# A change to a kernel

A Trainium2 kernel in raw Bass for eight cores. Each change is traced through the code before it is run; then its result is given, and at the end why.

## The inputs

From the reference program:

~~~python
kernel_name = 'mk_seq_preln_d1_jaxref_4096_05d227'
def setup_inputs(seed: int = 0):
    np.random.seed(seed)
    _w = jnp.asarray
    def _L0_attn_setup():
        import jax, jax.numpy as jnp
        import numpy as np
        DIM = 4096
        N_HEADS = 32
        HEAD_DIM = DIM // N_HEADS
        key = jax.random.key(seed)
        k0, k1, k2, k3, k4 = jax.random.split(key, 5)
        B, T = (2, 2048)
        x = jax.random.normal(k0, (B, T, DIM), dtype=jnp.float32)
        s = 1.0 / np.sqrt(DIM)
        wq = jax.random.normal(k1, (DIM, DIM), dtype=jnp.float32) * s
        wk = jax.random.normal(k2, (DIM, HEAD_DIM), dtype=jnp.float32) * s
        wv = jax.random.normal(k3, (DIM, HEAD_DIM), dtype=jnp.float32) * s
        wo = jax.random.normal(k4, (DIM, DIM), dtype=jnp.float32) * s
        return {'x': x, 'wq': wq, 'wk': wk, 'wv': wv, 'wo': wo}
    _L0_attn_in = _L0_attn_setup()
    def _L0_ffn_setup():
        import jax, jax.numpy as jnp
        import numpy as np
        B, S, D, O, E, R = (2, 4096, 4096, 4096, 8, 16)
        TOP_K = 2
        SCALING = 32.0 / 16.0
        key = jax.random.key(seed)
        k = jax.random.split(key, 6)
        x = jax.random.normal(k[0], (B, S, D), dtype=jnp.float32)
        W_base = jax.random.normal(k[1], (O, D), dtype=jnp.float32) * 0.02
        b_base = jax.random.normal(k[2], (O,), dtype=jnp.float32) * 0.02
        W_router = jax.random.normal(k[3], (E, D), dtype=jnp.float32) * 0.01
        lora_A = jax.random.normal(k[4], (E, R, D), dtype=jnp.float32) * (1.0 / np.sqrt(D))
        lora_B = jax.random.normal(k[5], (E, O, R), dtype=jnp.float32) * 0.02
        return {'x': x, 'W_base': W_base, 'b_base': b_base, 'W_router': W_router, 'lora_A': lora_A, 'lora_B': lora_B}
    _L0_ffn_in = _L0_ffn_setup()
    _d = {
        "L0_attn_x": _L0_attn_in["x"],
        "L0_attn_wq": _L0_attn_in["wq"],
        "L0_attn_wk": _L0_attn_in["wk"],
        "L0_attn_wv": _L0_attn_in["wv"],
        "L0_attn_wo": _L0_attn_in["wo"],
        "L0_ffn_W_base": _L0_ffn_in["W_base"],
        "L0_ffn_b_base": _L0_ffn_in["b_base"],
        "L0_ffn_W_router": _L0_ffn_in["W_router"],
        "L0_ffn_lora_A": _L0_ffn_in["lora_A"],
        "L0_ffn_lora_B": _L0_ffn_in["lora_B"],
    }
    _x0 = _d["L0_attn_x"]
    _d["L0_attn_x"] = jax.random.normal(jax.random.fold_in(jax.random.key(seed), 1), (1, 8192, 4096), dtype=_x0.dtype)
    del _x0
    return _d
~~~

## The kernel

This version passes the check below. Parts that the changes do not touch are left out, as marked.

~~~python
import contextlib
import numpy as np
import ml_dtypes
import concourse.bass as bass
import concourse.mybir as mybir
from concourse.bass_utils import run_bass_kernel_spmd
from concourse.alu_op_type import AluOpType as OP
F32 = mybir.dt.float32
BF16 = mybir.dt.bfloat16
AF = mybir.ActivationFunctionType
bf = ml_dtypes.bfloat16
D = 4096
T = 8192
NCHUNK = 32
NGROUP = 16
NEARLY = 8
NENT = 64
SCALE = 1.0 / float(np.sqrt(128.0))
SHIFT = -10.0
MASKED = -30000.0
NU = 8
EPS = 1e-5
NB = 4
NL = 5
LOW, HIGH = range(0, 4), range(4, 8)
UNITS = ([(s, tt) for s in range(6) for tt in range(8)]
# ... lines 27 to 29 left out
UNIT_OF = {u: n for n, u in enumerate(UNITS)}
FINAL_UNIT = [max(n for n, u in enumerate(UNITS) if u[0] == s) for s in range(16)]
QUARTER_UNIT = [UNIT_OF[(7, 3)] - 1 + (10 * k) // 16 for k in range(16)] + [
    UNIT_OF[(8, 0)] + (3 * k) // 4 for k in range(16)]
QUARTERS_AT = {n: [k for k in range(32) if QUARTER_UNIT[k] == n] for n in QUARTER_UNIT}
ROUTER_AT = {QUARTER_UNIT[4 * tt + 3] + 1: tt for tt in range(8)}
EXPERT_AT = {QUARTER_UNIT[4 * tt + 3] + 2: tt for tt in range(8)}
def n_batches(e):
    return e // 2 + 1
FIRST_BATCH = [sum(n_batches(x) for x in range(e)) for e in range(NENT + 1)]
NBATCH = FIRST_BATCH[NENT]
BATCHES = [(e, [j for j in (2 * b, 2 * b + 1) if j <= e]) for e in range(NENT) for b in range(n_batches(e))]
POS = [sum(2 * ((n_batches(x) + 1) // 2) for x in range(e)) + i for e in range(NENT) for i in range(n_batches(e))]
AT_POS = {p: b for b, p in enumerate(POS)}
def before_in_slot(b):
    p = POS[b] - NU
    while p >= 0 and p not in AT_POS:
        p -= NU
    return AT_POS.get(p)
def sums_of(e):
    n, first = (e + 1) // 4, FIRST_BATCH[e]
    parts = max(1, (n + 3) // 4)
    out = []
    for i in range(parts):
        size = n // parts + (i < n % parts)
        rest = (e + 1) % 4 if i == parts - 1 else 0
        out.append((e, first, size, rest >= 2, rest % 2 == 1))
        first += 2 * size
    return out
SUMS = [x for e in range(NENT) for x in sums_of(e)]
SUMS_BY = [sum(1 for x in SUMS if x[0] < e) for e in range(NENT + 1)]
def last_batch(k):
    e, first, size, pair, single = SUMS[k]
    return first + 2 * size + pair + single - 1
STEPS = [(k, i) for k in range(len(SUMS)) for i in range(1, max(SUMS[k][2], 1) + 1)]
def is_end(n):
    k, i = STEPS[n]
    return i == max(SUMS[k][2], 1)
END_STEP = {STEPS[n][0]: n for n in range(len(STEPS)) if is_end(n)}
STEP_OF = {}
# ... lines 70 to 74 left out
def sum_ticks():
    add, den, inv = [], [], []
    for n, (k, i) in enumerate(STEPS):
        e, first = SUMS[k][0], SUMS[k][1]
        if not is_end(n):
            add.append(first + 2 * i + 1)
            continue
        slack = 5 if e >= 12 else 3
        a = max(last_batch(k), den[k - NRED] if k >= NRED else 0)
        add.append(a)
        d = max(a + slack, den[-1] + 1 if k else 0)
        if k == SUMS_BY[e] and e >= 1:
            d = max(d, inv[e - 1][0] + (3 if e >= 12 else 1))
        den.append(d)
        if k == SUMS_BY[e + 1] - 1:
            inv.append((d, d + 1) if e >= 12 else (d, d))
            assert e + 2 >= NENT or inv[e][1] <= FIRST_BATCH[e + 2] + 1
    for b in range(NBATCH):
        old = before_in_slot(b)
        assert old is None or add[STEP_OF[old]] < b
    assert add == sorted(add)
    return add, den, inv
NRED = 4
ADD_TICK, DEN_TICK, INV_TICK = sum_ticks()
WINDOW = 117
WINDOW_0 = 12
SQUARES_AT = {1 + 4 * part: part for part in range(8)}
STAT_AT = {4 + 4 * part: part for part in range(8)}
STAT_COPY_AT, MEAN_AT, MEAN_COPY_AT, MEAN_SQUARE_AT, VARIANCE_AT = 33, 35, 36, 38, 40
KEY_AT = {43 + c: c for c in range(NCHUNK)}
INVERSE_AT, SCALED_MEAN_AT, KEYS_AT = 44, 47, 75
VALUE_AT = {77 + c: c for c in range(NCHUNK)}
VALUES_AT, TRANSPOSES_AT, VALUE_COPY_AT = 109, 112, 113
def late_tick(tick):
    return NEARLY + (tick - WINDOW_0) // WINDOW, (tick - WINDOW_0) % WINDOW
HALVES = [(0, 0), (1, 0), (0, 1), (1, 1)] + [(ot, hh) for ot in range(2, 32) for hh in range(2)]
LAST_HALF = {ot: i for i, (ot, hh) in enumerate(HALVES)}
EARLY_QUARTER = {2 + (29 * j) // 16: j for j in range(4 * NEARLY)}
# ... lines 113 to 124 left out
def build_nc():
    nc = bass.Bass("TRN2", target_bir_lowering=False)
    xown = nc.dram_tensor("xown", [1024, D], F32, kind="ExternalInput").ap()
    xt = nc.dram_tensor("xt", [NGROUP, 128, NCHUNK * 512], F32, kind="ExternalInput").ap()
    wqh = nc.dram_tensor("wqh", [32, 128, D], F32, kind="ExternalInput").ap()
    wkvh = nc.dram_tensor("wkvh", [128, NCHUNK * 256], F32, kind="ExternalInput").ap()
    woh = nc.dram_tensor("woh", [8, 128, NCHUNK * 512], F32, kind="ExternalInput").ap()
    wbh = nc.dram_tensor("wbh", [8, 128, NCHUNK * 512], F32, kind="ExternalInput").ap()
    bbase = nc.dram_tensor("bbase", [1, D], F32, kind="ExternalInput").ap()
    wra_in = nc.dram_tensor("wra", [128, NCHUNK * 136], F32, kind="ExternalInput").ap()
    bflat = nc.dram_tensor("bflat", [128, D], F32, kind="ExternalInput").ap()
    ident_in = nc.dram_tensor("identc", [128, 128], BF16, kind="ExternalInput").ap()
    diag_in = nc.dram_tensor("diagc", [128, 512], BF16, kind="ExternalInput").ap()
    pad_in = nc.dram_tensor("padc", [128, 512], BF16, kind="ExternalInput").ap()
    sel_in = nc.dram_tensor("selc", [128, 256], F32, kind="ExternalInput").ap()
    out_d = nc.dram_tensor("out", [1024, D], F32, kind="ExternalOutput").ap()
    x2scr = nc.dram_tensor("x2scr", [1024, D], F32).ap()
    held = contextlib.ExitStack()
    def left(stack, name, shape, dtype):
        return stack.enter_context(nc.sbuf_tensor(name, shape, dtype, side="left"))
    def right(stack, name, shape, dtype):
        return stack.enter_context(nc.sbuf_tensor(name, shape, dtype, side="right"))
    with held:
# ... lines 148 to 151 left out
        ones = left(held, "ones", [128, 128], BF16)
        eps_t = left(held, "epst", [128, 1], F32)
        shift = left(held, "shift", [128, 1], F32)
# ... lines 155 to 162 left out
        KV = left(held, "KV", [128, 16384], BF16)
# ... lines 164 to 176 left out
        p3 = contextlib.ExitStack()
        uring = right(p3, "uring", [128, NU * 1024], BF16)
        red = [right(p3, f"red{i}", [128, 512], BF16) for i in range(NRED)]
        sinv = right(p3, "sinv", [128, 512], F32)
        inv16 = right(p3, "inv16", [128, 16], F32)
        p3.close()
        pk.close()
        p4 = contextlib.ExitStack()
# ... lines 185 to 219 left out
        def wkv_early(c, v):
            base = 4096 if c < 16 else 12288 - 4096
            return KV[:, base + c * 256 + v * 128:base + c * 256 + (v + 1) * 128]
        def wkv_late(c, v):
            return xnT[:, 24576 + c * 256 + v * 128:24576 + c * 256 + (v + 1) * 128]
        def key_tile(j):
            return KV[:, j * 128:(j + 1) * 128]
        def value_tile(j):
            return KV[:, 8192 + j * 128:8192 + (j + 1) * 128]
        def u_t(b, n, at=0):
            s = (POS[b] % NU) * 1024 + at * 512
            return uring[:, s:s + n * 512]
        big = [held.enter_context(nc.psum_tensor(f"big{i}", [128, 1024], F32)) for i in range(2)]
        bank = [held.enter_context(nc.psum_tensor(f"bank{i}", [128, 512], F32)) for i in range(4)]
        qps = [big[0][:, 0:512], big[0][:, 512:1024]]
        kps = [big[1][:, 0:512], big[1][:, 512:1024]]
        vps = [bank[0][:], bank[1][:]]
        ppv = vps
        den = bank[2][:]
        kvb = bank[3][:]
        ptx = [p[:].bitcast(BF16) for p in bank]
        yps = [big[0][:, 0:512], big[0][:, 512:1024], big[1][:, 0:512], big[1][:, 512:1024]]
        ptq = [bank[0][:].bitcast(BF16), bank[1][:].bitcast(BF16)]
        pr = bank[2][:, 0:136]
        pth = bank[3][:, 0:64].bitcast(BF16)
        def stat_bank(g):
            return den if g < NEARLY else kvb
        def k_bank(g):
            return kps[g % 2] if g < NEARLY else kvb
        def v_bank(g):
            return vps[g % 2] if g < NEARLY else kvb
# ... lines 251 to 254 left out
        def sem(name):
            return semstack.enter_context(nc.semaphore(f"sem_{name}"))
        with semstack:
# ... lines 258 to 270 left out
            d_mm, d_var, a_lnk, a_rsk, d_mr = (sem(n) for n in ("d_mm", "d_var", "a_lnk", "a_rsk", "d_mr"))
            p_k, d_kr, d_k, p_v, d_vr, d_v, p_vt, a_vt = (
                sem(n) for n in ("p_k", "d_kr", "d_k", "p_v", "d_vr", "d_v", "p_vt", "a_vt"))
            p_sc, a_exp, p_pv, d_t, d_red, p_den, d_rec, d_ri, d_rb, d_raw = (
                sem(n) for n in ("p_sc", "a_exp", "p_pv", "d_t", "d_red", "p_den", "d_rec", "d_ri", "d_rb", "d_raw"))
            c_w = [sem(f"c_w{i}") for i in range(3)]
            c_res = [sem(f"c_res{i}") for i in range(2)]
            c_sum = [sem(f"c_sum{i}") for i in range(2)]
# ... lines 279 to 286 left out
            def after_setup(e):
                e.wait_ge(c_setup, 16)
                e.wait_ge(g_const, 4)
            def after_attention(e):
                e.wait_ge(p_pv, NBATCH)
                e.wait_ge(p_den, len(SUMS))
                e.wait_ge(d_raw, NENT)
                e.wait_ge(a_vt, NGROUP)
            def stored(e, s, tt):
                n = UNIT_OF[(s, tt)]
                e.wait_ge(c_sum[n % 2], 16 * (n // 2 + 1))
            def pe(t):
                after_setup(t)
                def own_quarter(n):
                    tt, q = n // 4, n % 4
                    if q == 0:
                        t.wait_ge(a_ap, tt + 1)
                    if n >= 4:
                        e, m = (a_te, d_te)[n % 2], n // 2 - 1
                        t.wait_ge(e, m)
                    for c in range(8):
                        ins = t.transpose(ptx[n % 4][:, c * 128:(c + 1) * 128],
                                          xnb[tt % 2][:, (8 * q + c) * 128:(8 * q + c + 1) * 128], ident[:])
                    ins.then_inc(p_tx, 1)
                def weight_sums():
                    t.wait_ge(c_wkv, 32)
                    for v in range(2):
                        for c in range(NCHUNK):
                            ins = t.matmul(kvb[:, v:v + 1], wkv_early(c, v), ones[:, 0:1],
                                           start=(c == 0), stop=(c == NCHUNK - 1))
                    ins.then_inc(p_S, 1)
                def stat_part(g, part, xs):
                    t.wait_ge(d_sq, 8 * (g - NEARLY) + part + 1)
# ... lines 320 to 345 left out
                def mean_square(g):
                    if g >= NEARLY:
                        t.wait_ge(a_mu, g + 1)
                        t.matmul(stat_bank(g), sel[:, 128:256], kA[:], start=True, stop=True).then_inc(p_ex, 1)
                        return
                    t.wait_ge(d_as, 32 * (g + 1))
                    if g >= 1:
                        t.wait_ge(d_var, g)
                    t.matmul(stat_bank(g), mean_w, kC[:], start=True, stop=True).then_inc(p_ex, 1)
                def value_transposes(g):
                    t.wait_ge(d_v, g + 1)
                    for i in range(4):
                        ins = t.transpose(kvb.bitcast(BF16)[:, i * 128:(i + 1) * 128],
                                          vT[:, i * 128:(i + 1) * 128], ident[:])
                    ins.then_inc(p_vt, 1)
# ... lines 361 to 413 left out
                def late_part(tick):
                    g, o = late_tick(tick)
                    if not NEARLY <= g < NGROUP:
                        return
                    if o in STAT_AT:
                        part = STAT_AT[o]
                        jq = 4 * (g - NEARLY) + part // 2
                        t.wait_ge(c_xl[jq % NL], 16 * (jq // NL + 1))
                        if part == 0:
                            t.wait_ge(a_vt, g)
                        stat_part(g, part, xl[jq % NL])
                    if o == MEAN_AT:
                        mean(g)
                    if o == MEAN_SQUARE_AT:
                        mean_square(g)
                    if o in KEY_AT:
                        c = KEY_AT[o]
                        if c == 0:
                            t.wait_ge(c_wkvl, 16)
                            t.wait_ge(d_var, g + 1)
                        jq = 4 * (g - NEARLY) + c // 8
                        ins = t.matmul(kvb, wkv_late(c, 0), xl[jq % NL][:, (c % 8) * 512:(c % 8 + 1) * 512],
                                       start=(c == 0), stop=(c == NCHUNK - 1))
                        if c == NCHUNK - 1:
                            ins.then_inc(p_k, 1)
                    if o in VALUE_AT:
                        c = VALUE_AT[o]
                        if c == 0:
                            t.wait_ge(d_kr, g + 1)
                        jq = 4 * (g - NEARLY) + c // 8
                        ins = t.matmul(kvb, wkv_late(c, 1), xl[jq % NL][:, (c % 8) * 512:(c % 8 + 1) * 512],
                                       start=(c == 0), stop=(c == NCHUNK - 1))
                        if c % 8 == 7:
                            ins.then_inc(p_vq, 1)
                    if o == TRANSPOSES_AT:
                        value_transposes(g)
                def scores(b):
                    e, tiles = BATCHES[b]
                    if b == 0:
                        t.wait_ge(a_q, 64)
                        t.wait_ge(c_mask, 32)
                    if b == 1:
                        t.wait_ge(d_k, NEARLY)
                    if b >= 2:
                        t.wait_ge(a_exp, b - 1)
                    if e % 4 == 0 and e in tiles:
                        t.wait_ge(d_k, e // 4 + 1)
                        t.wait_ge(a_vt, e // 4 + 1)
                    for i, j in enumerate(tiles):
                        to = big[b % 2][:, i * 512:(i + 1) * 512]
                        masks = [m for m, on in ((padneg, j == 0), (diagneg, j == e)) if on]
                        ins = t.matmul(to, key_tile(j), qr[:, 4096 + e * 512:4096 + (e + 1) * 512],
                                       start=True, stop=not masks)
                        for m in masks:
                            ins = t.matmul(to, ident[:], m[:], start=False, stop=m is masks[-1])
                    ins.then_inc(p_sc, 1)
                def weighted(b):
                    e, tiles = BATCHES[b]
                    t.wait_ge(a_exp, b + 1)
                    if b == FIRST_BATCH[e] and e >= 2:
                        t.wait_ge(d_raw, e - 1)
                    if b == 0:
                        t.wait_ge(d_v, NEARLY)
                    for i, j in enumerate(tiles):
                        ins = t.matmul(ppv[e % 2], value_tile(j), u_t(b, 1, i),
                                       start=(j == 0), stop=(j == e))
                    ins.then_inc(p_pv, 1)
                def denominators(k):
                    e = SUMS[k][0]
                    t.wait_ge(d_red, END_STEP[k] + 1)
                    if k == SUMS_BY[e] and e >= 1:
                        t.wait_ge(d_rec, e)
                    if k == 0:
                        t.wait_ge(d_var, NEARLY)
                    t.matmul(den, ones[:], red[k % NRED][:], start=(k == SUMS_BY[e]),
                             stop=(k == SUMS_BY[e + 1] - 1)).then_inc(p_den, 1)
                done = 0
                for b in range(NBATCH + 4):
                    if b < NBATCH:
                        scores(b)
                    if 2 <= b < NBATCH + 2:
                        weighted(b - 2)
                    while done < len(SUMS) and DEN_TICK[done] <= b:
                        denominators(done)
                        done += 1
                    if b < NBATCH:
                        late_part(b)
                while done < len(SUMS):
                    denominators(done)
                    done += 1
                def quarter(n):
                    t.wait_ge(a_ap2, n + 1)
                    if n >= 2:
                        t.wait_ge(d_te2, n - 1)
                    for c in range(8):
                        ins = t.transpose(ptq[n % 2][:, c * 128:(c + 1) * 128],
                                          xn2q[n % 2][:, c * 128:(c + 1) * 128], ident[:])
                    ins.then_inc(p_tx2, 1)
                def router(tt):
                    if tt == 0:
                        t.wait_ge(c_wra, 16)
                    t.wait_ge(d_te2, 4 * tt + 4)
                    if tt >= 1:
                        t.wait_ge(a_lgx, tt)
                        t.wait_ge(d_hw, tt)
                    for c in range(NCHUNK):
                        ins = t.matmul(pr, raw3[:, tt, c * 128:(c + 1) * 128], wra3[:, c, :],
                                       start=(c == 0), stop=(c == NCHUNK - 1))
                    ins.then_inc(p_r, 1)
                def expert_transpose(tt):
                    t.wait_ge(d_hw, tt + 1)
                    if tt >= 1:
                        t.wait_ge(a_ht, tt)
                    t.transpose(pth, hw[:], ident[:]).then_inc(p_ht, 1)
                t.wait_ge(a_exp, NBATCH)
                for n, (s, tt) in enumerate(UNITS):
                    for k in QUARTERS_AT.get(n, ()):
                        quarter(k)
                    if n in ROUTER_AT:
                        router(ROUTER_AT[n])
# ... lines 534 to 536 left out
                    if s == 0:
                        t.wait_ge(d_raw, 8 * tt + 8)
                    if n >= NB:
                        t.wait_ge(d_y, n - NB + 1)
# ... lines 541 to 544 left out
                    if s >= 8:
# ... lines 546 to 548 left out
                        ins = t.matmul(yps[n % NB], h_wT[:, tt * 128:(tt + 1) * 128],
                                       bbf[:, (s - 8) * 512:(s - 7) * 512], start=False, stop=True)
                    ins.then_inc(p_y, 1)
            def act(s):
                after_setup(s)
# ... lines 554 to 568 left out
                def own_copy(n):
                    tt, q = n // 4, n % 4
                    s.wait_ge(p_tx, n + 1)
                    s.copy(xnT3[:, 8 * q:8 * q + 8, tt * 128:(tt + 1) * 128],
                           ptx[n % 4].rearrange("p (c n) -> p c n", c=8)).then_inc(a_te, 1)
                def copy_query(hid):
                    ot, hh = HALVES[hid]
                    s.wait_ge(p_q, hid + 1)
                    s.copy(qr[:, 4096 + hh * 16384:4096 + (hh + 1) * 16384].rearrange(
                               "p (k h r) -> p k h r", k=32, h=32)[:, :, ot, :],
                           qps[hid % 2].rearrange("p (k r) -> p k r", k=32)).then_inc(a_q, 1)
                def early_squares(j, r):
                    if r == 0:
                        s.wait_ge(c_xe[j % 2], 16 * (j // 2 + 1))
                    if 8 * j + r >= 1:
                        s.wait_ge(d_as, 8 * j + r)
                    s.activation(sqf, xe[j % 2][:, r * 512:(r + 1) * 512], AF.Square,
                                 bias=0.0, scale=1.0).then_inc(a_sqf, 1)
                def copy_stats(g):
                    s.wait_ge(p_st, g - NEARLY + 1)
                    s.wait_ge(d_v, g)
                    s.copy(kA[:], stat_bank(g)).then_inc(a_st, 1)
                def copy_mean(g):
                    s.wait_ge(p_mu, g + 1)
                    s.copy(kB[:], kvb).then_inc(a_mu, 1)
                def inverse_std(g):
                    s.wait_ge(d_var, g + 1)
                    s.activation(kC[:], kC[:], AF.Ln, bias=eps_t[:], scale=1.0).then_inc(a_lnk, 1)
                    s.wait_ge(a_lnk, g + 1)
                    s.activation(kC[:], kC[:], AF.Exp, bias=0.0, scale=-0.5).then_inc(a_rsk, 1)
                def copy_values(g):
                    s.wait_ge(p_vt, g + 1)
                    s.copy(KV[:, 8192 + g * 512:8192 + (g + 1) * 512],
                           kvb.bitcast(BF16)[:, 0:512]).then_inc(a_vt, 1)
# ... lines 603 to 630 left out
                def exponentials(b):
                    e, tiles = BATCHES[b]
                    n = len(tiles) * 512
                    s.wait_ge(p_sc, b + 1)
                    old = before_in_slot(b)
                    if old is not None:
                        s.wait_ge(p_pv, old + 1)
                        s.wait_ge(d_red, STEP_OF[old] + 1)
                    s.activation(u_t(b, len(tiles)), big[b % 2][:, 0:n], AF.Exp, bias=shift[:],
                                 scale=SCALE).then_inc(a_exp, 1)
                def late_part(tick):
                    g, o = late_tick(tick)
                    if not NEARLY <= g < NGROUP:
                        return
                    if o == STAT_COPY_AT:
                        copy_stats(g)
                    if o == MEAN_COPY_AT:
                        copy_mean(g)
                    if o == INVERSE_AT:
                        inverse_std(g)
                    if o == VALUE_COPY_AT:
                        copy_values(g)
# ... lines 653 to 655 left out
                def load_quarter(n):
                    tt, q = n // 4, n % 4
                    stored(s, 2 * q, tt)
                    stored(s, 2 * q + 1, tt)
                    if n >= 2:
                        s.wait_ge(a_ap2, n - 1)
                    s.dma_start(x2q[n % 2][:],
                                x2scr[tt * 128:(tt + 1) * 128, q * 1024:(q + 1) * 1024]).then_inc(
                        c_x2q[n % 2], 16)
                def norm2(tt):
                    s.wait_ge(d_nm2, tt + 1)
                    s.activation(lnv2[:, tt:tt + 1], mv2[:, 2 * tt + 1:2 * tt + 2], AF.Ln,
                                 bias=eps_t[:], scale=1.0).then_inc(a_ln2, 1)
                    s.wait_ge(a_ln2, tt + 1)
                    s.activation(rstd2[:, tt:tt + 1], lnv2[:, tt:tt + 1], AF.Exp, bias=0.0,
                                 scale=-0.5).then_inc(a_rs2, 1)
                    s.wait_ge(a_rs2, tt + 1)
                    s.activation(negmur2[:, tt:tt + 1], negmu2[:, tt:tt + 1], AF.Identity, bias=0.0,
                                 scale=rstd2[:, tt:tt + 1]).then_inc(a_nr2, 1)
                def apply_quarter(n):
                    tt = n // 4
                    if n % 4 == 0:
                        norm2(tt)
                        s.wait_ge(a_nr2, tt + 1)
                    s.wait_ge(c_x2q[n % 2], 16 * (n // 2 + 1))
                    if n >= 2:
                        s.wait_ge(p_tx2, n - 1)
                    s.activation(xn2q[n % 2][:], x2q[n % 2][:], AF.Identity,
                                 bias=negmur2[:, tt:tt + 1], scale=rstd2[:, tt:tt + 1]).then_inc(a_ap2, 1)
                def logits(tt):
                    s.wait_ge(p_r, tt + 1)
                    if tt >= 1:
                        s.wait_ge(d_rt, 11 * tt)
                    s.copy(lg[:], pr[:, 0:8]).then_inc(a_lgx, 1)
                    s.wait_ge(d_rt, 11 * tt + 7)
                    s.activation(ee[:], lg[:], AF.Exp, bias=negm1[:], scale=1.0).then_inc(a_ee, 1)
                def copy_expert(tt):
                    s.wait_ge(p_ht, tt + 1)
                    s.copy(h_wT[:, tt * 128:(tt + 1) * 128], pth).then_inc(a_ht, 1)
# ... lines 695 to 707 left out
            def dve(v):
# ... lines 709 to 721 left out
                def own_copy(n):
                    tt, q = n // 4, n % 4
                    v.wait_ge(p_tx, n + 1)
                    v.tensor_copy(xnT3[:, 8 * q:8 * q + 8, tt * 128:(tt + 1) * 128],
                                  ptx[n % 4].rearrange("p (c n) -> p c n", c=8)).then_inc(d_te, 1)
# ... lines 727 to 747 left out
                def squares(g, part, xs):
                    if 8 * (g - NEARLY) + part >= 1:
                        v.wait_ge(p_sq, 8 * (g - NEARLY) + part)
                    x = xs[:, (part % 2) * 2048:(part % 2 + 1) * 2048]
                    v.tensor_tensor(sq, x, x, OP.mult).then_inc(d_sq, 1)
                def variance(g):
                    v.wait_ge(a_mu, g + 1)
                    v.wait_ge(p_ex, g + 1)
                    v.tensor_tensor(kC[:], kB[:], kB[:], OP.mult).then_inc(d_mm, 1)
                    v.wait_ge(d_mm, g + 1)
                    v.tensor_tensor(kC[:], stat_bank(g), kC[:], OP.subtract).then_inc(d_var, 1)
                def scaled_mean(g):
                    v.wait_ge(a_rsk, g + 1)
                    v.tensor_tensor(kB[:], kB[:], kC[:], OP.mult).then_inc(d_mr, 1)
                def keys(g):
                    v.wait_ge(p_k, g + 1)
                    v.wait_ge(d_mr, g + 1)
                    v.tensor_tensor(kA[:], k_bank(g), kC[:], OP.mult).then_inc(d_kr, 1)
                    v.wait_ge(d_kr, g + 1)
                    v.scalar_tensor_tensor(KV[:, g * 512:(g + 1) * 512], kB[:], negS[:, 0:1], kA[:],
                                           OP.mult, OP.add).then_inc(d_k, 1)
                def values(g):
                    if g < NEARLY:
                        v.wait_ge(p_v, g + 1)
                    else:
                        v.wait_ge(p_vq, 4 * (g - NEARLY) + 4)
                    v.wait_ge(d_k, g + 1)
                    v.tensor_tensor(kA[:], v_bank(g), kC[:], OP.mult).then_inc(d_vr, 1)
                    v.wait_ge(d_vr, g + 1)
                    if g >= 1:
                        v.wait_ge(p_vt, g)
                    v.scalar_tensor_tensor(vT[:], kB[:], negS[:, 1:2], kA[:],
                                           OP.mult, OP.add).then_inc(d_v, 1)
# ... lines 781 to 803 left out
                def add_quad(n):
                    k, i = STEPS[n]
                    first = SUMS[k][1]
                    v.wait_ge(a_exp, first + 2 * i + 2)
                    if n >= 1:
                        v.wait_ge(d_red, n)
                    x = u_t(first, 4) if i == 1 else tsum
                    v.tensor_tensor(tsum, x, u_t(first + 2 * i, 4), OP.add).then_inc(d_red, 1)
                def end_sum(n):
                    nonlocal folds
                    k = STEPS[n][0]
                    e, first, size, pair, single = SUMS[k]
                    rest = first + 2 * size
                    v.wait_ge(a_exp, last_batch(k) + 1)
                    if n >= 1:
                        v.wait_ge(d_red, n)
                    if k >= NRED:
                        v.wait_ge(p_den, k - NRED + 1)
                    to = red[k % NRED][:]
                    half = tsum[:, 0:1024] if size else u_t(rest, 2)
                    if size:
                        x = tsum if size >= 2 else u_t(first, 4)
                        v.tensor_tensor(half, x[:, 0:1024], x[:, 1024:2048], OP.add).then_inc(d_t, 1)
                        folds += 1
                        v.wait_ge(d_t, folds)
                    if size and pair:
                        v.tensor_tensor(half, half, u_t(rest, 2), OP.add).then_inc(d_t, 1)
                        folds += 1
                        v.wait_ge(d_t, folds)
                    if not size and not pair:
                        v.tensor_copy(to, u_t(rest, 1)).then_inc(d_red, 1)
                    elif not single:
                        v.tensor_tensor(to, half[:, 0:512], half[:, 512:1024], OP.add).then_inc(d_red, 1)
                    else:
                        v.tensor_tensor(to, half[:, 0:512], half[:, 512:1024], OP.add).then_inc(d_t, 1)
                        folds += 1
                        v.wait_ge(d_t, folds)
                        v.tensor_tensor(to, to, u_t(rest + pair, 1), OP.add).then_inc(d_red, 1)
                def invert(e):
                    v.wait_ge(p_den, SUMS_BY[e + 1])
                    if e >= 1:
                        v.wait_ge(d_raw, e)
                    v.transpose(sinv[:], den).then_inc(d_rec, 1)
                    v.wait_ge(d_rec, e + 1)
                    v.reciprocal(inv16[:].unsqueeze(2),
                                 sinv[:].rearrange("p (b j) -> p b j", b=16)[:, :, 0:1]).then_inc(d_ri, 1)
                def normalise(e):
                    tt, k8 = e // 8, e % 8
                    v.wait_ge(d_ri, e + 1)
                    v.transpose(sinv[:].rearrange("p (b j) -> p b j", b=16),
                                inv16[:].unsqueeze(2).to_broadcast([128, 16, 32])).then_inc(d_rb, 1)
                    v.wait_ge(d_rb, e + 1)
                    v.wait_ge(p_pv, FIRST_BATCH[e + 1])
                    v.tensor_tensor(raw3[:, tt, :].rearrange("p (h k r) -> p h k r", h=32, k=8)[:, :, k8, :],
                                    ppv[e % 2].rearrange("p (h r) -> p h r", h=32),
                                    sinv[:].rearrange("p (h r) -> p h r", h=32),
                                    OP.mult).then_inc(d_raw, 1)
                def late_part(tick):
                    g, o = late_tick(tick)
                    if not NEARLY <= g < NGROUP:
                        return
                    if o in SQUARES_AT:
                        part = SQUARES_AT[o]
                        jq = 4 * (g - NEARLY) + part // 2
                        v.wait_ge(c_xl[jq % NL], 16 * (jq // NL + 1))
                        squares(g, part, xl[jq % NL])
                    if o == VARIANCE_AT:
                        variance(g)
                    if o == SCALED_MEAN_AT:
                        scaled_mean(g)
                    if o == KEYS_AT:
                        keys(g)
                    if o == VALUES_AT:
                        values(g)
                steps_done, inverted, normalised = 0, 0, 0
                for b in range(INV_TICK[-1][1] + 1):
                    if b < NBATCH:
                        late_part(b)
                    while normalised < NENT and INV_TICK[normalised][0] <= b:
                        if inverted == normalised:
                            invert(inverted)
                            inverted += 1
                        if INV_TICK[normalised][1] > b:
                            break
                        normalise(normalised)
                        normalised += 1
                    while steps_done < len(STEPS) and ADD_TICK[steps_done] <= b:
                        if is_end(steps_done):
                            end_sum(steps_done)
                        else:
                            add_quad(steps_done)
                        steps_done += 1
                assert steps_done == len(STEPS) and normalised == NENT
                def copy_quarter(n):
                    tt, q = n // 4, n % 4
                    v.wait_ge(p_tx2, n + 1)
                    if q == 0:
                        v.wait_ge(p_y, UNIT_OF[(7, tt)] + 1)
                    v.tensor_copy(qr[:, tt * 4096 + q * 1024:tt * 4096 + (q + 1) * 1024],
                                  ptq[n % 2]).then_inc(d_te2, 1)
                def route(tt):
                    r0 = 11 * tt
# ... lines 906 to 909 left out
                    v.wait_ge(d_rt, r0 + 1)
                    v.tensor_scalar(negm1[:], m1[:], -1.0, None, OP.mult).then_inc(d_rt, 1)
                    v.wait_ge(d_rt, r0 + 2)
                    v.tensor_scalar(mask1[:], lg[:], m1[:], None, OP.is_equal).then_inc(d_rt, 1)
                    v.wait_ge(d_rt, r0 + 3)
                    v.scalar_tensor_tensor(lg2[:], mask1[:], -1e30, lg[:], OP.mult,
# ... lines 916 to 918 left out
                    v.wait_ge(d_rt, r0 + 5)
                    v.tensor_scalar(mask2[:], lg2[:], m2[:], None, OP.is_equal).then_inc(d_rt, 1)
                    v.wait_ge(d_rt, r0 + 6)
                    v.tensor_add(sel2[:], mask1[:], mask2[:]).then_inc(d_rt, 1)
# ... lines 923 to 976 left out
                def load_kv_weights():
                    for h in range(2):
                        g.dma_start(KV[:, 4096 + h * 8192:8192 + h * 8192],
                                    wkvh[:, h * 4096:(h + 1) * 4096]).then_inc(c_wkv, 16)
                def load_wq(ot):
                    if ot >= 2:
                        g.wait_ge(p_q, LAST_HALF[ot - 2] + 1)
                    g.dma_start(wq[ot % 2][:], wqh[ot]).then_inc(c_wq[ot % 2], 16)
                def load_early(j):
                    if j >= 2:
                        old = j - 2
                        if old % 4 == 3:
                            g.wait_ge(p_v, old // 4 + 1)
                        else:
                            g.wait_ge(p_eq, 3 * (old // 4) + old % 4 + 1)
                        g.wait_ge(a_sqf, 8 * old + 8)
                        g.wait_ge(d_ax, 8 * old + 8)
                    g.dma_start(xe[j % 2], xt[j // 4][:, (j % 4) * 4096:(j % 4 + 1) * 4096]).then_inc(
                        c_xe[j % 2], 16)
                def load_late(jq):
                    if jq >= NL:
                        g.wait_ge(p_vq, jq - NL + 1)
                    g.dma_start(xl[jq % NL],
                                xt[NEARLY + jq // 4][:, (jq % 4) * 4096:(jq % 4 + 1) * 4096]).then_inc(
                        c_xl[jq % NL], 16)
                def load_slice(n):
                    src = woh if n < 8 else wbh
                    for p in range(8):
                        g.dma_start(ws[n % 3][:, p * 2048:(p + 1) * 2048],
                                    src[n % 8][:, p * 2048:(p + 1) * 2048]).then_inc(c_w[n % 3], 16)
                def load_bias(n):
                    g.dma_start(biasb[n % 3][:],
                                bbase[0:1, (n - 8) * 512:(n - 7) * 512].partition_broadcast(128)).then_inc(
                        c_bias[n % 3], 16)
# ... lines 1011 to 1054 left out
                def load_residual(n):
                    s_, tt = UNITS[n]
                    if n >= 2:
                        s.wait_ge(d_y, n - 1)
                    if s_ < 8:
                        src = xown[tt * 128:(tt + 1) * 128, s_ * 512:(s_ + 1) * 512]
                    else:
                        stored(s, s_ - 8, tt)
                        src = x2scr[tt * 128:(tt + 1) * 128, (s_ - 8) * 512:(s_ - 7) * 512]
                    s.dma_start(xres[n % 2][:], src).then_inc(c_res[n % 2], 16)
# ... lines 1065 to 1083 left out
                def _(t):
                    pe(t)
                @block.scalar
                def _(s):
                    act(s)
                @block.vector
                def _(v):
                    dve(v)
                @block.gpsimd
                def _(g):
                    pool(g)
                @block.sync
                def _(s):
                    sp(s)
    return nc
_NC_CACHE = []
# ... lines 1100 to 1112 left out
    def slices(w, width):
        n = w.shape[1] // width
        return np.ascontiguousarray(
            w.reshape(NCHUNK, 128, n, width).transpose(2, 1, 0, 3).reshape(n, 128, NCHUNK * width))
# ... lines 1117 to 1153 left out
~~~

## The check

Each version is built for the chip and then run in the instruction-level simulator with its race detector on. The run must end, and the outputs must be finite and agree with the reference within bounds. A version can fail by a data race, a semaphore race, a deadlock, NaN or inf, wrong values, a read of memory that it has not written, or a refusal by the build. The simulator fills memory that was never written with NaN and refuses most reads of bytes that still belong to an earlier tile.

## Change 1, to the kernel above

~~~diff
--- before.py
+++ after.py
@@ -79,16 +79,12 @@
         if not is_end(n):
             add.append(first + 2 * i + 1)
             continue
-        slack = 5 if e >= 12 else 3
-        a = max(last_batch(k), den[k - NRED] if k >= NRED else 0)
+        a = max(last_batch(k), den[SUMS[k - NRED][0]] if k >= NRED else 0)
         add.append(a)
-        d = max(a + slack, den[-1] + 1 if k else 0)
-        if k == SUMS_BY[e] and e >= 1:
-            d = max(d, inv[e - 1][0] + (3 if e >= 12 else 1))
-        den.append(d)
         if k == SUMS_BY[e + 1] - 1:
+            d = max(a + (5 if e >= 12 else 3), den[-1] + 1 if e else 0)
+            den.append(d)
             inv.append((d, d + 1) if e >= 12 else (d, d))
-            assert e + 2 >= NENT or inv[e][1] <= FIRST_BATCH[e + 2] + 1
     for b in range(NBATCH):
         old = before_in_slot(b)
         assert old is None or add[STEP_OF[old]] < b
@@ -96,6 +92,32 @@
     return add, den, inv
 NRED = 4
 ADD_TICK, DEN_TICK, INV_TICK = sum_ticks()
+def weighted_ticks():
+    pv, copy = [], []
+    for b, (e, tiles) in enumerate(BATCHES):
+        t = b + 2
+        if b == FIRST_BATCH[e] and e >= 1:
+            t = max(t, copy[e - 1] + 2)
+        pv.append(max(t, pv[-1] if b else 0))
+        if b + 1 == FIRST_BATCH[e + 1]:
+            copy.append(max(pv[b], INV_TICK[e - 1][1] if e else 0))
+    assert all(pv[b] <= b + NU - 2 for b in range(NBATCH))
+    return pv, copy
+PV_TICK, COPY_TICK = weighted_ticks()
+LAST_TICK = max(PV_TICK[-1], INV_TICK[-1][1], COPY_TICK[-1])
+NBUF = 3
+def buffer_uses():
+    uses = []
+    for tick in range(LAST_TICK + 1):
+        if tick < NBATCH:
+            uses.append(("scores", tick))
+        uses += [("den", e) for e in range(NENT - 1) if DEN_TICK[e] == tick]
+    buf = {u: n % NBUF for n, u in enumerate(uses)}
+    before = {u: uses[n - NBUF] for n, u in enumerate(uses) if n >= NBUF}
+    buf["den", NENT - 1] = 2
+    before["den", NENT - 1] = [u for u in uses if buf[u] == 2][-1]
+    return buf, before
+BUF, BEFORE = buffer_uses()
 WINDOW = 117
 WINDOW_0 = 12
 SQUARES_AT = {1 + 4 * part: part for part in range(8)}
@@ -178,6 +200,7 @@
         uring = right(p3, "uring", [128, NU * 1024], BF16)
         red = [right(p3, f"red{i}", [128, 512], BF16) for i in range(NRED)]
         sinv = right(p3, "sinv", [128, 512], F32)
+        praw = right(p3, "praw", [128, 512], F32)
         inv16 = right(p3, "inv16", [128, 16], F32)
         p3.close()
         pk.close()
@@ -229,21 +252,21 @@
         def u_t(b, n, at=0):
             s = (POS[b] % NU) * 1024 + at * 512
             return uring[:, s:s + n * 512]
-        big = [held.enter_context(nc.psum_tensor(f"big{i}", [128, 1024], F32)) for i in range(2)]
-        bank = [held.enter_context(nc.psum_tensor(f"bank{i}", [128, 512], F32)) for i in range(4)]
+        big = [held.enter_context(nc.psum_tensor(f"big{i}", [128, 1024], F32)) for i in range(3)]
+        bank = [held.enter_context(nc.psum_tensor(f"bank{i}", [128, 512], F32)) for i in range(2)]
         qps = [big[0][:, 0:512], big[0][:, 512:1024]]
         kps = [big[1][:, 0:512], big[1][:, 512:1024]]
-        vps = [bank[0][:], bank[1][:]]
-        ppv = vps
-        den = bank[2][:]
-        kvb = bank[3][:]
-        ptx = [p[:].bitcast(BF16) for p in bank]
+        vps = [big[2][:, 0:512], big[2][:, 512:1024]]
+        ppv = bank[0][:]
+        esb = bank[0][:]
+        kvb = bank[1][:]
+        ptx = [p.bitcast(BF16) for p in (vps[0], vps[1], bank[0][:], bank[1][:])]
         yps = [big[0][:, 0:512], big[0][:, 512:1024], big[1][:, 0:512], big[1][:, 512:1024]]
-        ptq = [bank[0][:].bitcast(BF16), bank[1][:].bitcast(BF16)]
-        pr = bank[2][:, 0:136]
-        pth = bank[3][:, 0:64].bitcast(BF16)
+        ptq = [vps[0].bitcast(BF16), vps[1].bitcast(BF16)]
+        pr = bank[0][:, 0:136]
+        pth = bank[1][:, 0:64].bitcast(BF16)
         def stat_bank(g):
-            return den if g < NEARLY else kvb
+            return esb if g < NEARLY else kvb
         def k_bank(g):
             return kps[g % 2] if g < NEARLY else kvb
         def v_bank(g):
@@ -271,8 +294,8 @@
             d_mm, d_var, a_lnk, a_rsk, d_mr = (sem(n) for n in ("d_mm", "d_var", "a_lnk", "a_rsk", "d_mr"))
             p_k, d_kr, d_k, p_v, d_vr, d_v, p_vt, a_vt = (
                 sem(n) for n in ("p_k", "d_kr", "d_k", "p_v", "d_vr", "d_v", "p_vt", "a_vt"))
-            p_sc, a_exp, p_pv, d_t, d_red, p_den, d_rec, d_ri, d_rb, d_raw = (
-                sem(n) for n in ("p_sc", "a_exp", "p_pv", "d_t", "d_red", "p_den", "d_rec", "d_ri", "d_rb", "d_raw"))
+            p_sc, a_exp, p_pv, d_pv, d_t, d_red, p_den, d_rec, d_ri, d_rb, d_raw = (
+                sem(n) for n in ("p_sc", "a_exp", "p_pv", "d_pv", "d_t", "d_red", "p_den", "d_rec", "d_ri", "d_rb", "d_raw"))
             c_w = [sem(f"c_w{i}") for i in range(3)]
             c_res = [sem(f"c_res{i}") for i in range(2)]
             c_sum = [sem(f"c_sum{i}") for i in range(2)]
@@ -289,7 +312,7 @@
                 e.wait_ge(g_const, 4)
             def after_attention(e):
                 e.wait_ge(p_pv, NBATCH)
-                e.wait_ge(p_den, len(SUMS))
+                e.wait_ge(p_den, NENT)
                 e.wait_ge(d_raw, NENT)
                 e.wait_ge(a_vt, NGROUP)
             def stored(e, s, tt):
@@ -447,6 +470,14 @@
                             ins.then_inc(p_vq, 1)
                     if o == TRANSPOSES_AT:
                         value_transposes(g)
+                def free_buffer(what, n):
+                    old = BEFORE.get((what, n))
+                    if old is None:
+                        return
+                    if old[0] == "scores":
+                        t.wait_ge(a_exp, old[1] + 1)
+                    else:
+                        t.wait_ge(d_rec, old[1] + 1)
                 def scores(b):
                     e, tiles = BATCHES[b]
                     if b == 0:
@@ -454,13 +485,14 @@
                         t.wait_ge(c_mask, 32)
                     if b == 1:
                         t.wait_ge(d_k, NEARLY)
-                    if b >= 2:
-                        t.wait_ge(a_exp, b - 1)
+                    if b == 2:
+                        t.wait_ge(d_v, NEARLY)
+                    free_buffer("scores", b)
                     if e % 4 == 0 and e in tiles:
                         t.wait_ge(d_k, e // 4 + 1)
                         t.wait_ge(a_vt, e // 4 + 1)
                     for i, j in enumerate(tiles):
-                        to = big[b % 2][:, i * 512:(i + 1) * 512]
+                        to = big[BUF["scores", b]][:, i * 512:(i + 1) * 512]
                         masks = [m for m, on in ((padneg, j == 0), (diagneg, j == e)) if on]
                         ins = t.matmul(to, key_tile(j), qr[:, 4096 + e * 512:4096 + (e + 1) * 512],
                                        start=True, stop=not masks)
@@ -470,37 +502,34 @@
                 def weighted(b):
                     e, tiles = BATCHES[b]
                     t.wait_ge(a_exp, b + 1)
-                    if b == FIRST_BATCH[e] and e >= 2:
-                        t.wait_ge(d_raw, e - 1)
+                    if b == FIRST_BATCH[e] and e >= 1:
+                        t.wait_ge(d_pv, e)
                     if b == 0:
                         t.wait_ge(d_v, NEARLY)
                     for i, j in enumerate(tiles):
-                        ins = t.matmul(ppv[e % 2], value_tile(j), u_t(b, 1, i),
+                        ins = t.matmul(ppv, value_tile(j), u_t(b, 1, i),
                                        start=(j == 0), stop=(j == e))
                     ins.then_inc(p_pv, 1)
-                def denominators(k):
-                    e = SUMS[k][0]
-                    t.wait_ge(d_red, END_STEP[k] + 1)
-                    if k == SUMS_BY[e] and e >= 1:
-                        t.wait_ge(d_rec, e)
-                    if k == 0:
-                        t.wait_ge(d_var, NEARLY)
-                    t.matmul(den, ones[:], red[k % NRED][:], start=(k == SUMS_BY[e]),
-                             stop=(k == SUMS_BY[e + 1] - 1)).then_inc(p_den, 1)
-                done = 0
-                for b in range(NBATCH + 4):
+                def denominators(e):
+                    t.wait_ge(d_red, END_STEP[SUMS_BY[e + 1] - 1] + 1)
+                    free_buffer("den", e)
+                    for k in range(SUMS_BY[e], SUMS_BY[e + 1]):
+                        ins = t.matmul(big[BUF["den", e]][:, 0:512], ones[:], red[k % NRED][:],
+                                       start=(k == SUMS_BY[e]), stop=(k == SUMS_BY[e + 1] - 1))
+                    ins.then_inc(p_den, 1)
+                weighed, done = 0, 0
+                for b in range(LAST_TICK + 1):
                     if b < NBATCH:
                         scores(b)
-                    if 2 <= b < NBATCH + 2:
-                        weighted(b - 2)
-                    while done < len(SUMS) and DEN_TICK[done] <= b:
+                    while weighed < NBATCH and PV_TICK[weighed] <= b:
+                        weighted(weighed)
+                        weighed += 1
+                    while done < NENT - 1 and DEN_TICK[done] <= b:
                         denominators(done)
                         done += 1
                     if b < NBATCH:
                         late_part(b)
-                while done < len(SUMS):
-                    denominators(done)
-                    done += 1
+                assert weighed == NBATCH and done == NENT - 1
                 def quarter(n):
                     t.wait_ge(a_ap2, n + 1)
                     if n >= 2:
@@ -527,6 +556,8 @@
                     t.transpose(pth, hw[:], ident[:]).then_inc(p_ht, 1)
                 t.wait_ge(a_exp, NBATCH)
                 for n, (s, tt) in enumerate(UNITS):
+                    if n == 1:
+                        denominators(NENT - 1)
                     for k in QUARTERS_AT.get(n, ()):
                         quarter(k)
                     if n in ROUTER_AT:
@@ -636,7 +667,7 @@
                     if old is not None:
                         s.wait_ge(p_pv, old + 1)
                         s.wait_ge(d_red, STEP_OF[old] + 1)
-                    s.activation(u_t(b, len(tiles)), big[b % 2][:, 0:n], AF.Exp, bias=shift[:],
+                    s.activation(u_t(b, len(tiles)), big[BUF["scores", b]][:, 0:n], AF.Exp, bias=shift[:],
                                  scale=SCALE).then_inc(a_exp, 1)
                 def late_part(tick):
                     g, o = late_tick(tick)
@@ -818,7 +849,7 @@
                     if n >= 1:
                         v.wait_ge(d_red, n)
                     if k >= NRED:
-                        v.wait_ge(p_den, k - NRED + 1)
+                        v.wait_ge(p_den, SUMS[k - NRED][0] + 1)
                     to = red[k % NRED][:]
                     half = tsum[:, 0:1024] if size else u_t(rest, 2)
                     if size:
@@ -839,11 +870,16 @@
                         folds += 1
                         v.wait_ge(d_t, folds)
                         v.tensor_tensor(to, to, u_t(rest + pair, 1), OP.add).then_inc(d_red, 1)
-                def invert(e):
-                    v.wait_ge(p_den, SUMS_BY[e + 1])
+                def copy_weighted(e):
+                    v.wait_ge(p_pv, FIRST_BATCH[e + 1])
                     if e >= 1:
                         v.wait_ge(d_raw, e)
-                    v.transpose(sinv[:], den).then_inc(d_rec, 1)
+                    v.tensor_copy(praw[:], ppv).then_inc(d_pv, 1)
+                def invert(e):
+                    v.wait_ge(p_den, e + 1)
+                    if e >= 1:
+                        v.wait_ge(d_raw, e)
+                    v.transpose(sinv[:], big[BUF["den", e]][:, 0:512]).then_inc(d_rec, 1)
                     v.wait_ge(d_rec, e + 1)
                     v.reciprocal(inv16[:].unsqueeze(2),
                                  sinv[:].rearrange("p (b j) -> p b j", b=16)[:, :, 0:1]).then_inc(d_ri, 1)
@@ -853,9 +889,9 @@
                     v.transpose(sinv[:].rearrange("p (b j) -> p b j", b=16),
                                 inv16[:].unsqueeze(2).to_broadcast([128, 16, 32])).then_inc(d_rb, 1)
                     v.wait_ge(d_rb, e + 1)
-                    v.wait_ge(p_pv, FIRST_BATCH[e + 1])
+                    v.wait_ge(d_pv, e + 1)
                     v.tensor_tensor(raw3[:, tt, :].rearrange("p (h k r) -> p h k r", h=32, k=8)[:, :, k8, :],
-                                    ppv[e % 2].rearrange("p (h r) -> p h r", h=32),
+                                    praw[:].rearrange("p (h r) -> p h r", h=32),
                                     sinv[:].rearrange("p (h r) -> p h r", h=32),
                                     OP.mult).then_inc(d_raw, 1)
                 def late_part(tick):
@@ -875,8 +911,8 @@
                         keys(g)
                     if o == VALUES_AT:
                         values(g)
-                steps_done, inverted, normalised = 0, 0, 0
-                for b in range(INV_TICK[-1][1] + 1):
+                steps_done, inverted, normalised, copied = 0, 0, 0, 0
+                for b in range(LAST_TICK + 1):
                     if b < NBATCH:
                         late_part(b)
                     while normalised < NENT and INV_TICK[normalised][0] <= b:
@@ -885,15 +921,21 @@
                             inverted += 1
                         if INV_TICK[normalised][1] > b:
                             break
+                        if copied == normalised:
+                            copy_weighted(copied)
+                            copied += 1
                         normalise(normalised)
                         normalised += 1
+                    while copied < NENT and COPY_TICK[copied] <= b:
+                        copy_weighted(copied)
+                        copied += 1
                     while steps_done < len(STEPS) and ADD_TICK[steps_done] <= b:
                         if is_end(steps_done):
                             end_sum(steps_done)
                         else:
                             add_quad(steps_done)
                         steps_done += 1
-                assert steps_done == len(STEPS) and normalised == NENT
+                assert steps_done == len(STEPS) and normalised == NENT and copied == NENT
                 def copy_quarter(n):
                     tt, q = n // 4, n % 4
                     v.wait_ge(p_tx2, n + 1)
~~~

### Trace

1. The hunks in order.
- `sum_ticks`: `den` becomes one entry per block e; `a` for sum k uses `den[SUMS[k - NRED][0]]`; the assert on `inv` goes.
- New `weighted_ticks` (PV_TICK, COPY_TICK), LAST_TICK, and `buffer_uses` (three PSUM buffers shared by scores and denominators).
- `praw` [128,512] F32 added on the right side of SBUF (2 KiB per partition).
- PSUM: `big` 3×2 banks, `bank` 2; `vps` moves to big[2], `ppv`/`esb`/`pr` to bank[0], `kvb`/`pth` to bank[1]; `ptx`, `ptq` remapped.
- Semaphore `d_pv` added; p_den now counts blocks (64).
- PE: `free_buffer`, `scores`, `weighted`, `denominators`, tick loop, and denominators(63) at unit n == 1.
- ACT: exponentials read `big[BUF]`. DVE: `end_sum` wait, `copy_weighted`, `invert`, `normalise`, loop.

2. PSUM total: 3×2 + 2 = 8 banks of 2 KiB, the same as 2×2 + 4. One [128,1024] F32 tile spans two banks, and each matmul writes one 512-column half. That fits.

3. Does `sum_ticks` run? For k ≥ 4, `den[SUMS[k-4][0]]` needs that block finished earlier in the list. SUMS per block: n = (e+1)//4, parts = max(1, ceil(n/4)). For e = 63, n = 16, parts = 4: k-4 for the first part lies in block 62. Parts never exceed 4, so sum k-4 is in an earlier block always, and `den` has entries for all blocks < e while e's parts are processed. No IndexError.

4. With all of a block's parts in `red` until the block's last end, are there enough `red` slots? Block 63 has 4 parts in 4 slots; its first part needs slot k-4, which belongs to block 62, so the wait `p_den >= SUMS[k-4][0]+1 = 63` needs denominators(62). In PE's loop denominators(62) runs at DEN_TICK[62], and on DVE the end_sum runs at a ≥ den[62]. denominators(62) waits for d_red of block 62's last step, already issued on DVE. No cycle here.

5. Are the asserts met? `assert add == sorted(add)` and the slot assert `add[STEP_OF[old]] < b` rest on the values. Block e=62: n=15, parts 4 (sizes 4,4,4,3), batches 32. Last batch of block 62 is FIRST_BATCH[63]-1; a = that; den[62] = FIRST_BATCH[63]+4. Block 63's first part: size 4, last_batch = FIRST_BATCH[63]+7; that exceeds den[62]. Mid block e=16: n=4, parts 1; 9 batches. den = a+5. Sum k-4 then lies in block 12, long past. Block 31: n=8, parts 2, block 32 likewise, k-4 two blocks earlier. Block 48: n=12, parts 3; k-4 for its first part is in block 46 or 47: block 47 has 3 parts, so k-4 is block 46's last part. Its second part meets block 47's first part: last_batch of second part is F+15 against den[47] = F-1+5 = F+4. So `max` keeps last_batch. Small e: one sum each, k-4 is block e-4; den[e-4] near batch end + 3 against four blocks later: e=4, a = FIRST_BATCH[5]-1 = 1+1+2+2+3-1 = 8; den[0] = 3. Fine. So `a` equals last_batch everywhere and add order matches the earlier order. The slot assert is no tighter than before.

6. Small `den`: e=0: a=0, d=3. e=1: a=1, d=max(4,4)=4. e=2: a=3, d=6. e=3: a=5, d=8. e=4: a=8, d=11. Strictly increasing. At e=11→12: last batches L11 = FIRST_BATCH[12]-1 = 41, d=44; e=12 has 7 batches, a=48, d=53. Invert for e<12 is at (d,d).

7. `weighted_ticks`: pv for e=0: b=0, t=2; copy[0]=max(2, 0)=2 . e=1 (b=1): t=max(3,4)=4; copy[1]=max(4, INV_TICK[0][1]=3)=4. e=2 (b=2,3): t=max(4,6)=6,6; copy=max(6,4)=6. Assert pv[b] ≤ b+6: b=2: 6≤8. e=3 (b=4,5): t=8,8; copy=max(8,6)=8. e=4 (b=6,7,8): t=10,10,10; copy=max(10,8)=10. e=5 (b=9..11): t=12,12,13; copy=max(13,11)=13. e=6 (b=12..15): t=15,15,16,17; copy=17 (INV 5: 11+3=14). e=7 (b=16): t=19. Lag stays ≤4. e=13: INV[12][1]=54, block 13 batches 49..55, ordinary. Block 12 batches 42..48, pv end 50. copy[12]=max(50, 44)=50; block 13 start max(51,52)=52; copy[13] = max(57,54)=57. The assert holds.

8. `exponentials(b)` waits `p_pv >= old+1`, old at most b-8 or nearer in batches (padded POS): POS rounds each block to even, so old can be b-7 or b-6. For e=0: positions 0; e=1 at 2; e=2 at 4,5; e=3 at 6,7; e=4 at 8,9,10 ; e=5 at 12. Batch 6 (pos 8) has old = pos 0 = batch 0: p_pv≥1. Batch 7 (pos 9): pos 1 empty, none. Batch 8 (pos 10): pos 2 = batch 1, issued at tick 4. Batch 9 (pos 12): pos 4 = batch 2, tick 6. Batch 10 (pos 13): batch 3, tick 6. Batch 11 (pos 14): pos 6, batch 4, tick 8. Distances are 6 or 7. With pv[old] ≤ old+6 ≤ b the weighted is issued at PE tick at or before b, but after scores(b); scores(b) does not wait on exp(b). PE scores(b+1) waits through the buffers on exp of earlier batches or on the invert of an earlier block's den. Is weighted(old) itself blocked? It waits a_exp old+1 and d_pv e. No loop through exp(b).

9. Buffers: the use order is scores(tick), then den at that tick. Each use waits for the use three back. At tick 3: scores 0..3, den 0 → n=4, buf 1, before = ("scores",1). scores 4 (tick 4): n=5, buf 2, before scores 2; den 1: n=6, buf 0, before = scores(3) (n=3). scores 5: n=7, buf 1, before den 0: wait d_rec ≥ 1. invert(0) is at DVE tick 3.

10. Does PE order match the enumeration? PE loop: scores(b), weighted, denominators at DEN_TICK[done] ≤ b; DEN strictly increasing so exactly at equality. Order matches. Past NBATCH only den uses remain, e=62 earlier. Fine.

11. Is `d_rec >= old+1` a deadlock risk? Scores(5) waits invert(0), which DVE issues at tick 3. DVE tick 3, in order: late part, invert(0): waits p_den 1, i.e. denominators(0), PE tick 3, which needs d_red of block 0's sum (DVE tick 0) and a_exp 2. normalise(0) needs d_pv 1; copy(0) at tick 2 came earlier, needing p_pv 1 (PE tick 2). Before tick 3, DVE did steps of ticks 0..2: sums 0 and 1 (add 0,1), a_exp 2. Fine.

12. Middle: e=1: DEN 4, at PE tick 4 after weighted(1), which waits d_pv ≥1. DVE tick 4: invert(1), normalise(1): copied==1 so copy_weighted(1) before normalise: waits p_pv 2; weighted(1) was issued at PE tick 4, before den(1). Good. copy waits d_raw 1 done. Then e=2: DVE tick 6: invert(2) waits p_den 3 (PE tick 6: scores 6, weighted 2,3, den 2). weighted(2) waits d_pv 2, DVE tick 4. weighted(3) waits a_exp 4. scores 6: uses through tick 6 are 0,1,2,3,d0,4,d1,5,6: n=8 for scores 6, before n=5, scores 4. Den 2: n=9, before d1 (n=6): d_rec 2, DVE tick 4. Fine. end_sum at DVE for block 2: a=3, tick 3, exp 4. All tick ≤ 6.

13. Larger e: DEN = a+5 = E+5, with E the block's last batch, INV=(E+5,E+6). PE tick E+5 runs den(e); DVE at tick E+5 waits for it; before it in DVE order are steps with ADD_TICK ≤ E+4, needing exp(E+4) at most (add_quad waits a_exp first+2i+2, tick first+2i+1: exp of that same batch). PE reaches scores(E+5) needing exps ≤ E+4. scores(E+6), (E+7) wait exps ≤ E+5 or earlier dens; scores(E+7) or (E+8) waits d_rec e+1, DVE tick E+5. exp(E+5) waits d_red of old slots, with add tick < E+5. COPY for e is max(E+2, INV[e-1][1]); weighted(first of e+1) at tick ≥ COPY+2 in PE waits d_pv e+1 from DVE tick COPY; DVE then has done ticks ≤ COPY. No cycle.

14. DVE waits inside late parts: values(g) and keys(g) wait PE late ticks; on PE late_part(b) runs last in tick b, on DVE first. KEYS_AT 75 against key matmul at 74; VALUES_AT 109 against 108. Strictly earlier ticks. VARIANCE 40 after MEAN_SQUARE 38. p_sq part from earlier ticks, apparently the part's stat 3 ticks later while squares are 4 apart. Unchanged.

15. Does `copy_weighted` order correctly? praw is overwritten only after `v.wait_ge(d_raw, e)`, so normalise(e-1) has read it; COPY_TICK ≥ INV_TICK[e-1][1], and in the DVE loop normalise runs before the trailing copy. So d_raw e is always issued before. In the inner branch copied==normalised, same. Could `copied` lag below `normalised`? No, normalise forces it.

16. ppv single bank: weighted(first of e) with start=True waits d_pv e, so the read of e-1 is complete. TensorE write against VectorE read on bank[0] is ordered. esb: mean_square early uses bank[0]; variance reads it; first weighted waits d_v ≥ 8, behind d_var on the same chain (d_v waits d_k, keys wait d_mr, from d_var). Closed by `t.wait_ge(d_v, NEARLY)`.

17. First use of buffers after the query phase: big[0] by scores 0 waits a_q 64; big[1] by scores 1 waits d_k 8 (kps); big[2] by scores 2 waits d_v 8 (vps). scores 0 before weighted. Den 0 uses buf 1 after scores 1. Now ptx: own_quarter writes big[2] halves, bank[0], bank[1], read by copies a_te/d_te; the first early use of vps, esb after those copies. The mapping keeps index positions: formerly ptx[0], ptx[1] were vps, ptx[2] was den=stat bank, ptx[3] kvb; the same roles now. The order is therefore the same relation per role.

18. Does old d_var wait in `denominators` matter? It guarded stat bank; that is now ppv's, guarded in step 16.

19. Final: denominators(63) at unit 1. buf 2; yps uses big[0], big[1] only, so no collision. before is the last use of buf 2. Units 0 and 1 write yps[0], yps[1] in big[0]: PE waits `a_exp NBATCH`, so scores read. But a den buffer in big[0] or big[1] must have been read by its invert. Unit 0 is s=0, tt=0: waits d_raw ≥ 8 only. Which buffer holds den 62? DEN[62]=FIRST_BATCH[63]+4, followed by scores through NBATCH-1 (27 more), so each buffer was reused, den 62's with d_rec 63. Closed by free_buffer.

20. Is unit 0 or 1 dependent on block 63? Unit 1 is (0,1): d_raw 16. denominators(63) is issued before unit 1's matmuls and waits d_red only. unit 0 waits its own weights (lines partly left out), not d_raw 64. Units with tt=7 (n=7) wait d_raw 64. However does the weight load for unit 0 wait on `after_attention`? That uses p_den ≥ 64, d_raw 64. Call sites are left out; ws loads and other consumers may call it. If unit 0's weights needed p_den 64, PE would block at unit 0, before den 63. The printed code only shows the definition; the former version also reached unit 0 after all attention was issued, so the call sites could be anywhere on it. Unit n ≥ 4 waits d_y n-3, which could include a residual buffer overlaid on attention space; den 63 precedes unit 1, so only unit 0's operands matter. ws loading for slice 0 waits in pool, whose lines are left out; its SBUF overlay is unseen.

21. p4's right-side tiles overlay p3 after close; `praw` shifts p3's layout by 2 KiB. Readers of p4 tiles are guarded by after_attention, whose `d_raw >= NENT` follows the last praw read. Yet tiles written before that wait (ws for slice 0, if it overlays only dead early memory) could now meet moved uring, red or sinv addresses. The allocations are left out (lines 185 to 219, 164 to 176), so no overlap can be shown. praw sits after sinv, so only inv16 moves.

22. quarter/router: ptq on big[2] first at QUARTER_UNIT (7,3)-1, long after den 63 is read: units with tt=7 wait d_raw 64. pr on bank[0], last read by copy_weighted(63), also before d_raw 64. pth on bank[1]: a_vt 16 long past, as unchanged role.

23. `v.transpose(sinv[:], big[..][:, 0:512])` reads one PSUM input, F32; `tensor_copy(praw, ppv)` likewise; normalise now has two SBUF inputs, praw and sinv, both at partition 0, the same quadrant. Legal. praw is written by copy_weighted before its read through `v.wait_ge(d_pv, e + 1)`.

24. PE tick loop end: LAST_TICK = max(PV[-1]=NBATCH+1, INV[63][1]=NBATCH-1+6, COPY). DEN 62 < NBATCH, so done==63. DVE after the loop: invert(63) at tick NBATCH+4 waits p_den 64, issued after unit 0. copy 63 at tick NBATCH+1 precedes it. normalise(63) at NBATCH+5 ≤ LAST_TICK. The asserts hold.

25. No fault was met. The riskiest new access is denominators(63) placed after unit 0, and the reuse of three PSUM buffers by scores and denominators, closed by `t.wait_ge(d_rec, old[1] + 1)` and `t.wait_ge(a_exp, old[1] + 1)`. What remains is whether unit 0's weights or the unseen callers of `after_attention` hold PE back, which the printed lines do not show. The forecast is a pass, with a deadlock at unit 0 as the main doubt.

Verdict before the run: it passes the check (chance of passing: 73 in 100).

### Result

The version passed the check. It also gave the right result on a Trainium2 chip.

## Why change 1 passed

A near version deadlocked:

~~~text
DeadlockException: Deadlock detected!
simulate(): machine quiescent with 5 timeline(s) still parked — deadlock:
  Core 0: DVE waits for an instruction of its own.
  Core 0: DVE is stuck at I-23491 (EventSemaphore, just before kernel.py:893): sem_d_pv (Sem161) is 1 and must be >= 2. DVE I-23495 (TensorCopy, kernel.py:877) would add 1, but comes 4 instructions after this wait, on the same engine; 62 more instructions would add to it.
[cut]
~~~

From that version to this one:

~~~diff
--- before.py
+++ after.py
@@ -922,4 +922,7 @@
                         if INV_TICK[normalised][1] > b:
                             break
+                        if copied == normalised:
+                            copy_weighted(copied)
+                            copied += 1
                         normalise(normalised)
                         normalised += 1
~~~

The tightest place is the DVE tick loop. `normalise` now has, before its product, `v.wait_ge(d_pv, e + 1)`, and only `copy_weighted(e)`, on the same in-order DVE queue, increments `d_pv`. If normalise(e) is issued first, DVE waits for itself.

The ticks do collide. For e = 1, `DEN_TICK` and both entries of `INV_TICK` are 4. `COPY_TICK` is max(4, 3) = 4 too. The trailing `while copied < NENT and COPY_TICK[copied] <= b` stands after the normalise loop, so alone it would issue the copy too late. The ties recur at e = 2 (6, 6) and e = 3 (8, 8). For e = 0 the copy is at 2 and normalise at 3.

What keeps it right is `if copied == normalised:` followed by `copy_weighted(copied)` before `normalise(normalised)`. The near version lacks exactly those three lines. Its message shows the result: `sem_d_pv` is 1 (from copy 0), the wait needs 2, and the TensorCopy that would add 1 comes "4 instructions after this wait, on the same engine". The printed e = 1 arithmetic gives that pair. The deciding rule, that an engine stuck on a wait never reaches its own later increment, comes from the message.

The trace in hindsight. The forecast was right. Step 12 decided it: e = 1 has copy and normalise both at tick 4, and the branch puts the copy first; step 15 adds that the copy still follows normalise(e-1).

False: step 8, "Distances are 6 or 7", holds for the batches it lists but not for all; batch 19 (position 23) finds 15 empty and reaches position 7, batch 5, a distance of 14. Step 21, "moved uring, red or sinv addresses": these are allocated before `praw`, so only `inv16` can move, as the step's own end says.

Step 20, "waits d_red only", leaves out `free_buffer("den", e)`; its wait on `a_exp` is already met by `t.wait_ge(a_exp, NBATCH)`.

Step 25 names other accesses as riskiest; the near run shows a fault at the copy order instead. Steps 20 and 21 rested on left-out lines, and the pass settles both doubts for this program.

To carry over. When a change splits a consumer into a copy and a later use on one in-order engine, tied by a semaphore, compare both issue ticks for the first small blocks and check that the loop emits the copy first when they are equal.
